# A change to a kernel

A Trainium2 kernel in raw Bass. Each change is traced through the code before it is run; then its result is given, and at the end why.

## The inputs

From the reference program:

~~~python
kernel_name = 'mk_decoder_preln_d1_seqx_r4_a8ff14'
~~~

The reference program's inputs, by name, type and shape:

~~~text
x: float32 [8, 512, 256]
ctx_1024: float32 [8, 512, 256]
L0_attn_Wqkv: float32 [256, 768]
L0_attn_bqkv: float32 [768]
L0_attn_Wln: float32 [256, 256]
L0_attn_bln: float32 [256]
L0_xattn_Wq: float32 [1024, 256]
L0_xattn_bq: float32 [1024]
L0_xattn_Wk: float32 [1024, 256]
L0_xattn_bk: float32 [1024]
L0_xattn_Wv: float32 [1024, 256]
L0_xattn_bv: float32 [1024]
L0_xattn_Wo: float32 [256, 1024]
L0_xattn_bo: float32 [256]
L0_ffn_router_w: float32 [256, 16]
L0_ffn_router_b: float32 [16]
L0_ffn_w1: float32 [16, 256, 512]
L0_ffn_b1: float32 [16, 512]
L0_ffn_w2: float32 [16, 512, 256]
L0_ffn_b2: float32 [16, 256]
~~~

## The kernel

This version passes the check below. Parts that the changes do not touch are left out, as marked.

~~~python
from contextlib import ExitStack
import numpy as np
import concourse.bass as bass
from concourse import mybir
F32 = mybir.dt.float32
F32R = mybir.dt.float32r
BF16 = mybir.dt.bfloat16
I32 = mybir.dt.int32
ACT = mybir.ActivationFunctionType
ALU = mybir.AluOpType
AX = mybir.AxisListType
P = 128
B, S, D = 8, 512, 256
N_TILES = S // P
KC = D // P
# ... lines 16 to 18 left out
E, TOPK, FF = 16, 4, 512
# ... lines 20 to 23 left out
RT = ROWS // P
# ... lines 25 to 41 left out
ID, GATE = D, D + 1
# ... lines 43 to 46 left out
GATE_AT = (0, 32, 64)
NY, NT, NT_AT, MORE_TAILS, Y_AT, MORE_Y = 3, 5, 15, 4, 18, 3
assert NY == GROUP
X_BUFS = 4
# ... lines 51 to 64 left out
    def of(self, event):
        assert self.order[self.given] == event, (self.sem, self.order[self.given], event)
        self.given += 1
        return self.sem
# ... lines 69 to 71 left out
    def wait_ge(self, signal, event, when=True):
        if when and self.passed.get(id(signal), 0) < signal.value[event]:
            self.engine.wait_ge(signal.sem, signal.value[event])
            self.passed[id(signal)] = signal.value[event]
class Phase:
    def __init__(self, nc, stack, sems, name):
        self.nc, self.stack, self.sems, self.name = nc, stack, sems, name
    def sb(self, name, shape, dtype=F32):
        return self.stack.enter_context(self.nc.sbuf_tensor(f"{self.name}_{name}", shape, dtype))
    def bank(self, name):
        return self.stack.enter_context(self.nc.psum_tensor(f"{self.name}_{name}", [P, 512], F32))
    def banks(self, name, n):
        return self.stack.enter_context(self.nc.psum_tensor(f"{self.name}_{name}", [P, n, 512], F32))
    def counts(self, name, events):
        return Signal(self.nc, self.sems, f"{self.name}_{name}", events)
    def landed(self, name, events):
        return Signal(self.nc, self.sems, f"{self.name}_{name}", events, 16)
# ... lines 89 to 91 left out
        self.cT0, self.xT0 = cT0, xT0
        self.ident, self.power = sb("ident", [P, P]), sb("power", [P, N_TILES])
        self.xn, self.x1_0, self.ctx32 = sb("xn", [P, N_TILES, D]), sb("x1_0", [P, N_TILES, D]), sb("ctx32", [P, KC, S])
        self.bqT, self.bkT, self.bvT = (sb(name, [P, PAIRS]) for name in ("bqT", "bkT", "bvT"))
# ... lines 96 to 108 left out
        self.x_in = [sb(f"x{i}", [P, RT, PAY]) for i in range(2)]
# ... lines 110 to 115 left out
class Tables:
# ... lines 117 to 131 left out
    def late_slots(self, dve, w, done, ident, number):
        n = N_HALVES + 1
        one, group, groups = (self.scr.rearrange("p i e -> p (i e)")[:, i * E:i * E + n] for i in (0, 2, 4))
        owner, before, row, some, half, unit, used = (self.of_tile[:, i:i + 1] for i in range(7))
        mult, add, sub = ALU.mult, ALU.add, ALU.subtract
# ... lines 137 to 153 left out
    def count_late(self, dve, w, done, kept, count):
        one, given, cum, taken, halves, cum_halves = (self.scr[:, i, :] for i in range(6))
        mult, add, sub = ALU.mult, ALU.add, ALU.subtract
# ... lines 157 to 185 left out
    def find_late_owners(self, dve, w, done, kept):
        one, tiles, cum, taken, halves, cum_halves = (self.scr[:, i, :] for i in range(6))
        owner, before, row, some, half, unit, used = (self.of_tile[:, i:i + 1] for i in range(7))
        mult, add, sub = ALU.mult, ALU.add, ALU.subtract
# ... lines 190 to 200 left out
        dve.tensor_tensor(used, before, owner, op=sub).then_inc(done.of("filled"), 1)
# ... lines 202 to 209 left out
        dve.tensor_tensor(cum_halves, cum_halves, cum, op=sub).then_inc(done.of("cum_more"), 1)
        dve.tensor_tensor(halves, halves, tiles, op=sub).then_inc(done.of("more"), 1)
# ... lines 212 to 219 left out
        dve.tensor_reduce(owner, hit, AX.X, add).then_inc(done.of("owner"), 1)
        dve.tensor_tensor(tiles, hit, tiles, op=mult).then_inc(done.of("hit_tiles"), 1)
        w.wait_ge(done, "hit_tiles")
        dve.tensor_reduce(before, tiles, AX.X, add).then_inc(done.of("before"), 1)
        dve.tensor_scalar(some, owner, float(E), None, ALU.is_lt).then_inc(done.of("some"), 1)
        dve.tensor_tensor(behind[:, 0:1], one[:, 0:1], hit[:, 0:1], op=sub).then_inc(done.of("first"), 1)
        dve.tensor_tensor(behind[:, 1:E], hit[:, 0:E - 1], hit[:, 1:E], op=sub).then_inc(done.of("behind"), 1)
# ... lines 227 to 229 left out
        dve.tensor_reduce(used, taken, AX.X, add).then_inc(done.of("used"), 1)
        dve.tensor_tensor(owner, owner, some, op=mult).then_inc(done.of("owner_some"), 1)
    def find_late_rows(self, dve, w, done, ahead):
        owner, before, row, some, half, unit, used = (self.of_tile[:, i:i + 1] for i in range(7))
        mult, add, sub = ALU.mult, ALU.add, ALU.subtract
        of_kind = self.scr[:, 5, 0:UNUSED_KINDS]
        w.wait_ge(done, "owner_some")
        dve.tensor_tensor(row, row, before, op=sub).then_inc(done.of("row"), 1)
# ... lines 238 to 251 left out
        dve.tensor_tensor(row, row, before, op=sub).then_inc(done.of("row_past"), 1)
        w.wait_ge(done, "row_past")
        dve.scalar_tensor_tensor(row, row, some, before, op0=mult, op1=add).then_inc(done.of("row_some"), 1)
# ... lines 255 to 272 left out
            dve.tensor_tensor(routing["landed"][back - 1][:, SURE_TILES:MOE_TILES], adds, ahead.landed_before[:, one_back], op=ALU.add
                              ).then_inc(done.of(("landed", back)), 1)
    def count_tiles(self, dve, w, done, count):
        one, tiles, cum = (self.scr[:, i, :] for i in range(3))
        mult, add, sub = ALU.mult, ALU.add, ALU.subtract
# ... lines 278 to 288 left out
        for at, (first, n) in LATE_W2:
# ... lines 290 to 299 left out
    def find_owners(self, dve, w, done, number):
        one, tiles, cum, hit = (self.scr[:, i, :] for i in range(4))
        owner, before, row, some, meets_1, meets_2, used = (self.of_tile[:, i:i + 1] for i in range(7))
        mult, add, sub = ALU.mult, ALU.add, ALU.subtract
# ... lines 304 to 306 left out
        dve.tensor_reduce(owner, hit, AX.X, add).then_inc(done.of("owner"), 1)
        dve.tensor_tensor(tiles, hit, tiles, op=mult).then_inc(done.of("hit_tiles"), 1)
        w.wait_ge(done, "hit_tiles")
        dve.tensor_reduce(before, tiles, AX.X, add).then_inc(done.of("before"), 1)
    def find_rows(self, dve, w, done, number, kept):
        cum = self.scr[:, 2, :]
        owner, before, row, some, meets_1, meets_2, used = (self.of_tile[:, i:i + 1] for i in range(7))
        mult, add, sub = ALU.mult, ALU.add, ALU.subtract
        w.wait_ge(done, "before")
        dve.tensor_tensor(row, number[:], before, op=sub).then_inc(done.of("row"), 1)
# ... lines 317 to 327 left out
        dve.tensor_tensor(kept.used[:, 1:E], cum[:, 1:E], cum[:, 0:E - 1], op=sub).then_inc(done.of("part"), 1)
# ... lines 329 to 338 left out
            dve.tensor_tensor(routing["landed"][back - 1][:, back:n], bank[0:1, (1 + back) * P + back:(1 + back) * P + n],
                              ahead.landed_before[:, 0:n - back], op=ALU.add).then_inc(done.of(("landed", back)), 1)
def split3(a, b):
    (ah, al), (bh, bl) = a, b
    return ((al, bh), (ah, bl), (ah, bh))
def f32(ap):
    return ap.bitcast(F32)
def row_of(vector, n):
    return vector.rearrange("(a n) -> a n", a=1).broadcast_to([P, n])
# ... lines 348 to 351 left out
def first_attention(nc, sems, d, x1_dram, W, ahead, routing):
    with ExitStack() as stack:
        p = Phase(nc, stack, sems, "a1")
        sb, signal, landed = p.sb, p.counts, p.landed
        cols = lambda name, n=D: sb(name, [P, N_TILES, n])
        pair = lambda name, shape: tuple(sb(f"{name}_{part}", shape, F32R) for part in ("hi", "lo"))
# ... lines 358 to 360 left out
        wln32, wvT32 = (chunk_in[:, i * KC * D:(i + 1) * KC * D].rearrange("p (k n) -> p k n", k=KC) for i in range(2))
        Wall = pair("wall", [P, KC, 3 * D])
        Wln, WvT, kvl = (pair(name, [P, KC, D]) for name in ("wln", "wvT", "kvl"))
        last_row, last_of_v = sb("last_row", [P, 512]), sb("last_of_v", [P, KC])
        bvT, bln = sb("bvT", [P, KC]), sb("bln", [P, D])
        w_mean = sb("w_mean", [P, KC, 2])
        x_in = [cols(f"x{i}") for i in range(X_BUFS)]
        x1 = [x1_both[:, i, :].rearrange("p (t c) -> p t c", c=D) for i in range(2)]
        stage = x1_both[:].rearrange("p i n -> p (i n)")[:, 0:KC * 512].rearrange("p (k n) -> p k n", k=KC)
        stats, mv = sb("ln_stats", [P, N_TILES, 6]), sb("ln_mv", [P, N_TILES, 2])
        rstd = sb("ln_rstd", [P, N_TILES])
        ones, half = sb("ones", [P, 2]), sb("half", [P, N_TILES])
# ... lines 373 to 379 stand in the diff
        s4, qf = [sb(f"s4_{i}", [P, N_TILES]) for i in range(2)], sb("qf", [P, N_TILES])
        k4, k2s = cols("k4"), [pair(f"k2s{i}", [P, N_TILES, D]) for i in range(2)]
        knorm, k4_rows = sb("knorm", [P, KC]), sb("k4_rows", [P, 2, D])
        T = [p.bank(f"T{i}") for i in range(2)]
        work = [p.bank(f"work{i}") for i in range(4)]
        KV, NB = p.bank("KV"), p.bank("NB")
        chunks = [(name, c) for name in W for c in range(KC)]
        batches, inputs = list(range(B)), list(range(B + 1))
        halves = [(b, u) for b in batches for u in range(2)]
        tiles = [(b, t) for b in batches for t in range(N_TILES)]
# ... lines 390 to 407 stand in the diff
        work_pe, work_ev = signal("work_pe", turns), signal("work_ev", [key for key in turns if key[0] != "qk"])
        v_hi, v_lo = signal("v_hi", halves), signal("v_lo", halves)
        squared = signal("squared", [(b, t, part) for b, t in tiles for part in ("k", "q", "q4")])
        s2_eps, s2_inv = (signal(n, halves) for n in ("s2_eps", "s2_inv"))
# ... lines 412 to 419 left out
        chunk_scaled = signal("chunk_scaled", [i for i, (name, _) in enumerate(chunks) if name == "WqT"])
        chunk_hi, chunk_lo = signal("chunk_hi", range(len(chunks))), signal("chunk_lo", range(len(chunks)))
        x1_back, ctx_in, ctx_hi, ctx_lo = landed("x1_back", [0]), landed("ctx_in", [0]), signal("ctx_hi", [0]), signal("ctx_lo", [0])
        small_in = landed("small_in", ["bqT", "bkT", "bvT", "bo", "rw", "rb"])
        b2_zero, b2_in = signal("b2_zero", [0]), landed("b2_in", range(len(GATE_AT)))
        b2_ready, halves_set = signal("b2_ready", ["cast", "hi", "lo"]), signal("halves_set", [0])
        mask_set, bq_scaled, bo_added = signal("mask_set", ["fill", "identb", "maskb"]), signal("bq_scaled", [0]), signal("bo_added", [0])
        x_of = lambda b: x_in[b % X_BUFS] if b < B else ahead.x1_0
        chunk_of = lambda b: b - 1 if 1 <= b <= len(chunks) else None
        def sync(sp):
            w = Waits(sp)
            load = lambda b: sp.dma_start(x_in[b % X_BUFS][:], d['x'][b].rearrange("(t p) c -> p t c", p=P)
# ... lines 432 to 445 stand in the diff
            w.wait_ge(b2_zero, 0)
            for i, at in enumerate(GATE_AT):
                sp.dma_start(b2[at:at + E], d['b2']).then_inc(b2_in.of(i), 16)
            for name, tile in (("bq", ahead.bqT), ("bk", ahead.bkT), ("bv", ahead.bvT)):
                sp.dma_start(tile[:], d[name].rearrange("(k p) -> p k", p=P), allow_slow_non_contiguous=True
                             ).then_inc(small_in.of(name + "T"), 16)
            sp.dma_start(ahead.bo, row_of(d['bo'], D)).then_inc(small_in.of("bo"), 16)
            sp.dma_start(ahead.rw[:], rows('router_w')).then_inc(small_in.of("rw"), 16)
            sp.dma_start(ahead.rb[:], row_of(d['router_b'], E)).then_inc(small_in.of("rb"), 16)
            for b in range(B + 1):
                k = chunk_of(b + 1)
                if k is not None:
                    name, c = chunks[k]
                    w.wait_ge(w_lo, "wvT")
                    w.wait_ge(chunk_lo, k - 1, k >= 1)
                    sp.dma_start(chunk_in, d[name][c * P:(c + 1) * P, :]).then_inc(chunk_loaded.of(k), 16)
                if b == len(chunks):
                    w.wait_ge(chunk_lo, len(chunks) - 1)
                    sp.dma_start(ahead.ctx32[:], rows_of_ctx(0)).then_inc(ctx_in.of(0), 16)
                if b == 4:
                    w.wait_ge(x1_stored[0], 0)
                    sp.dma_start(ahead.x1_0[:], x1_dram[0]).then_inc(x1_back.of(0), 16)
# ... lines 468 to 471 left out
                if b >= 1:
                    sp.dma_start(x1_dram[b - 1], x1[(b - 1) % 2][:]).then_inc(x1_stored[(b - 1) % 2].of(b - 1), 16)
        def tensor(pe, project_early):
            w = Waits(pe)
            def turn(key):
                i = turn_at[key]
                before = turns[i - 4] if i >= 4 else None
                if before is not None and before[0] == "qk":
                    w.wait_ge(squared, (*before[1:], "q"))
                elif before is not None:
                    w.wait_ge(work_ev, before)
                return bank_of(key)
            def transpose_x(b):
                w.wait_ge(x_norm, b)
                for c in range(KC):
                    w.wait_ge(sqT_hi, (b - 2, c), b >= 2)
                    w.wait_ge(sqT_lo, (b - 2, c), b >= 2)
                    w.wait_ge(xT_lo, (b - 1, c), b == 1)
                    for t in range(N_TILES):
                        m = pe.transpose(T[c][:, t * P:(t + 1) * P], xn[:, t, c * P:(c + 1) * P], ident[:])
                    m.then_inc(xT_pe.of((b, c)), 1)
            def combine_weights():
                w.wait_ge(w_lo, "wvT")
                for c in range(KC):
                    for k in range(KC):
                        for i, (a, ww) in enumerate(split3(WvT, Wln)):
                            m = pe.matmul(KV[:, c * D:(c + 1) * D], a[:, k, c * P:(c + 1) * P], ww[:, k, :],
                                          start=(k == 0 and i == 0), stop=(k == KC - 1 and i == 2))
                m.then_inc(vl_pe.of("weight"), 1)
            def project_qk(b, *ts):
                w.wait_ge(xT_hi, (b, KC - 1))
                w.wait_ge(xT_lo, (b, KC - 1))
# ... lines 504 to 534 stand in the diff
                        w.wait_ge(squared, (done, N_TILES - 1, "q4"))
                        w.wait_ge(xT_hi, (b, c))
                        w.wait_ge(xT_lo, (b, c))
                        for t in range(N_TILES):
                            m = pe.transpose(T[c][:, t * P:(t + 1) * P], sq_q[done % 2][:, t, c * P:(c + 1) * P], ident[:])
# ... lines 540 to 568 left out
                else:
                    w.wait_ge(work_ev, ("vl", B - 1, 1))
                    project_early("project_v", (0, 0))
                if done >= 0:
# ... lines 573 to 576 left out
                    for u in range(2):
                        bank = turn(("y", done, u))
                        for t in (2 * u, 2 * u + 1):
                            for c in range(KC):
                                for i, (a, ww) in enumerate(split3(sqT, kvl)):
                                    m = pe.matmul(bank[:, (t % 2) * D:(t % 2 + 1) * D], a[:, c, t * P:(t + 1) * P],
                                                  ww[:, c, :], start=(c == 0 and i == 0),
                                                  stop=(c == KC - 1 and i == 2))
                        m.then_inc(work_pe.of(("y", done, u)), 1)
# ... lines 586 to 595 stand in the diff
                w.wait_ge(k2_lo, (b - 1, u), b >= 1)
                w.wait_ge(k4_ev, (b - 1, u), b >= 1)
                for t in (2 * u, 2 * u + 1):
                    w.wait_ge(work_pe, ("qk", b, t))
                    act.activation(sq_k[:, t, :], bank_of(("qk", b, t))[:, D:512], ACT.Square, accum_out=s2[b % 2][:, t, 1:2]
                                   ).then_inc(squared.of((b, t, "k")), 1)
                    act.activation(sq_q[b % 2][:, t, :], bank_of(("qk", b, t))[:, 0:D], ACT.Square, accum_out=s2[b % 2][:, t, 0:1]
                                   ).then_inc(squared.of((b, t, "q")), 1)
                    w.wait_ge(squared, (b, t, "q"))
                    act.activation(sq4[:], sq_q[b % 2][:, t, :], ACT.Square, accum_out=s4[b % 2][:, t:t + 1]
                                   ).then_inc(squared.of((b, t, "q4")), 1)
            def split_v(b, u):
                w.wait_ge(work_pe, ("vl", b, u))
                w.wait_ge(kv_pe, b - 2, b >= 2)
                act.activation(v[b % 2][0][:, 2 * u:2 * u + 2, :], bank_of(("vl", b, u))[:].rearrange("p (t c) -> p t c", c=D), ACT.Copy
                               ).then_inc(v_hi.of((b, u)), 1)
            def split_k(b, u):
                w.wait_ge(s2_inv, (b, u))
                w.wait_ge(kv_pe, b - 2, b >= 2)
                for t in (2 * u, 2 * u + 1):
                    i = act.activation(k2s[b % 2][0][:, t, :], sq_k[:, t, :], ACT.Copy, scale=s2[b % 2][:, t, 1:2])
                i.then_inc(k2_hi.of((b, u)), 1)
            def fourth(b, u):
                w.wait_ge(k4_sum, b - 1, b >= 1)
# ... lines 620 to 636 stand in the diff
            w.wait_ge(bvT_in, "in")
# ... lines 638 to 649 stand in the diff
                if done >= 0:
                    fourth(done, 1)
                    w.wait_ge(work_pe, ("y", done - 1, 1) if done >= 1 else None, done >= 1)
                    for c in range(KC):
                        w.wait_ge(sqT_pe, (done, c))
                        act.activation(sqT[0][:, c, :], T[c][:], ACT.Copy).then_inc(sqT_hi.of((done, c)), 1)
                if b < B:
                    split_k(b, 0)
                    fourth(b, 0)
                k = chunk_of(b)
                if k is not None:
# ... lines 661 to 663 left out
                    act.activation(W[name][0][:, c, :], chunk_in, ACT.Copy).then_inc(chunk_hi.of(k), 1)
                if b == len(chunks) + 1:
                    w.wait_ge(ctx_in, 0)
                    act.activation(ahead.cT0[0][:], ahead.ctx32[:], ACT.Copy).then_inc(ctx_hi.of(0), 1)
                if done >= 0:
                    w.wait_ge(kv_pe, done)
                    w.wait_ge(kn_inv, done)
                    w.wait_ge(work_pe, ("y", done - 1, 1) if done >= 1 else None, done >= 1)
                    for c in range(KC):
                        act.activation(kvl[0][:, c, :], (KV, NB)[c][:, 0:D], ACT.Copy, scale=knorm[:, c:c + 1]
                                       ).then_inc(kvl_hi.of((done, c)), 1)
                if b < B:
                    square(b, 1)
                    transpose_x(b + 1)
                    split_v(b, 1)
                    split_k(b, 1)
        def vector(dve):
# ... lines 681 to 689 stand in the diff
                for t in range(N_TILES):
                    i = dve.bn_aggr(mv[:, t, :], stats[:, t, :])
                i.then_inc(x_mv.of(b), 1)
                w.wait_ge(x_mv, b)
                dve.tensor_scalar(rstd[:], mv[:, :, 1], LN_EPS, None, add).then_inc(x_var.of(b), 1)
            def normalise(b):
                w.wait_ge(x_rstd, b)
                w.wait_ge(xT_pe, (b - 1, KC - 1), b >= 1)
                n = D - 1 if b < B else D
                for t in range(N_TILES):
# ... lines 700 to 709 stand in the diff
                w.wait_ge(kv_pe, b - 2, b >= 2)
                dve.tensor_tensor(v[b % 2][1][:, ts, :], taken, f32(v[b % 2][0][:, ts, :]), op=sub).then_inc(v_lo.of((b, u)), 1)
                w.wait_ge(x_biased, b)
                dve.tensor_tensor(x_in[b % X_BUFS][:, ts, :], taken, x_in[b % X_BUFS][:, ts, :], op=add).then_inc(work_ev.of(("vl", b, u)), 1)
            def invert(b, u):
                ts = slice(2 * u, 2 * u + 2)
                inv = s2[b % 2]
                w.wait_ge(squared, (b, 2 * u + 1, "q4"))
                dve.tensor_scalar(inv[:, ts, :], inv[:, ts, :], EPS_SUM, None, add).then_inc(s2_eps.of((b, u)), 1)
                w.wait_ge(s2_eps, (b, u))
                dve.reciprocal(inv[:, ts, :], inv[:, ts, :]).then_inc(s2_inv.of((b, u)), 1)
# ... lines 721 to 724 left out
            def split_k(b, u):
                w.wait_ge(kv_pe, b - 2, b >= 2)
                w.wait_ge(k2_hi, (b, u))
                for t in (2 * u, 2 * u + 1):
                    i = dve.scalar_tensor_tensor(k2s[b % 2][1][:, t, :], sq_k[:, t, :], s2[b % 2][:, t, 1:2], f32(k2s[b % 2][0][:, t, :]), op0=mult, op1=sub)
                i.then_inc(k2_lo.of((b, u)), 1)
            def weigh_q(b):
# ... lines 732 to 736 left out
                dve.tensor_scalar(r[:], r[:], EPS_NORM, float(S) ** 0.5, ALU.max, mult).then_inc(s4_b.of(b), 1)
# ... lines 738 to 742 left out
            def take_y(b, u):
                w.wait_ge(work_ev, ("vl", b, u))
                w.wait_ge(qf_ev, b)
                w.wait_ge(x1_stored[b % 2], b - 2, b >= 2)
                w.wait_ge(work_pe, ("y", b, u))
                for t in (2 * u, 2 * u + 1):
                    i = dve.scalar_tensor_tensor(x1[b % 2][:, t, :], bank_of(("y", b, u))[:, (t % 2) * D:(t % 2 + 1) * D],
                                                 qf[:, t:t + 1], x_in[b % X_BUFS][:, t, :], op0=mult, op1=add)
                i.then_inc(work_ev.of(("y", b, u)), 1)
            def get_b2_ready():
# ... lines 753 to 755 left out
                hi_rows, lo_rows = slice(0, GATE_AT[2]), slice(GATE_AT[2], P)
                dve.tensor_copy(ahead.b2s[hi_rows, :], b2[hi_rows]).then_inc(b2_ready.of("hi"), 1)
                dve.tensor_tensor(ahead.b2s[lo_rows, :], b2[lo_rows], f32(b2_hi[lo_rows]), op=sub).then_inc(b2_ready.of("lo"), 1)
            def repeat_halves():
                w.wait_ge(mask_set, "maskb")
                for odd in range(2):
                    for half_ in range(2):
                        mine, theirs = slice(HD * odd, HD * odd + HD), slice(HD * half_, HD * half_ + HD)
                        dve.tensor_copy(ahead.ident_of[mine, half_, :], identb[theirs])
                        i = dve.tensor_copy(ahead.mask_of[mine, half_, :], maskb[theirs])
# ... lines 766 to 792 stand in the diff
            w.wait_ge(v_last, "neg")
            for k in range(KC):
# ... lines 795 to 809 stand in the diff
                    take_vl(b, 0)
                if done >= 0:
                    add_fourth(done)
                if b == 1:
# ... lines 814 to 816 left out
                if done >= 0:
                    w.wait_ge(work_pe, ("y", done - 1, 1) if done >= 1 else None, done >= 1)
                    for c in range(KC):
                        w.wait_ge(sqT_hi, (done, c))
                        dve.tensor_tensor(sqT[1][:, c, :], T[c][:], f32(sqT[0][:, c, :]), op=sub).then_inc(sqT_lo.of((done, c)), 1)
                if 1 <= b < B:
                    normalise(b + 1)
# ... lines 824 to 836 left out
                if done >= 0:
                    w.wait_ge(kn_inv, done)
                    for c in range(KC):
                        w.wait_ge(kvl_hi, (done, c))
                        dve.scalar_tensor_tensor(kvl[1][:, c, :], (KV, NB)[c][:, 0:D], knorm[:, c:c + 1],
                                                 f32(kvl[0][:, c, :]), op0=mult, op1=sub).then_inc(kvl_lo.of((done, c)), 1)
# ... lines 843 to 852 left out
        def gpsimd(pool):
            w = Waits(pool)
            def find_mean(b):
                w.wait_ge(x_var, b)
                pool.tensor_tensor(rstd[:], rstd[:], power[:], op=ALU.pow).then_inc(x_rstd.of(b), 1)
            def add_bln(b):
                w.wait_ge(bln_in, "in")
                w.wait_ge(x_loaded[b % X_BUFS], b)
# ... lines 861 to 901 left out
            for b in range(B + 1):
# ... lines 903 to 909 left out
                if k is not None:
                    name, c = chunks[k]
                    hi, lo = (x[:, c, :] for x in W[name])
                    w.wait_ge(chunk_hi, k)
                    w.wait_ge(k2_lo, (b, 0))
                    pool.tensor_tensor(lo, chunk_in, f32(hi), op=ALU.subtract).then_inc(chunk_lo.of(k), 1)
                if b == len(chunks) + 1:
                    w.wait_ge(ctx_hi, 0)
                    pool.tensor_tensor(ahead.cT0[1][:], ahead.ctx32[:], f32(ahead.cT0[0][:]), op=ALU.subtract).then_inc(ctx_lo.of(0), 1)
# ... lines 919 to 936 left out
TURNS = (((0, (0,)),), ((0, (1, 3)),), ((1, (0,)),), ((1, (1, 3)),), ((0, (2,)), (1, (2,))))
# ... lines 938 to 957 left out
def attention_plan():
    plan = [("begin", None), ("project_k", 0), ("project_v", (0, 0)), ("project_q", 0), ("project_v", (0, 1))]
    high_w2, low_w2 = ((lambda *mine, step=step: [(step, e_) for e_ in mine]) for step in ("high_w2", "low_w2"))
    for n in range(B * PAIRS + 1):
        b, p = divmod(n, PAIRS)
        done, coming = b - 1, b + 1
        turns = [("turn", (n - 1, i)) for i in range(len(TURNS))] if n >= 1 else []
# ... lines 965 to 1021 left out
        for step, at in steps:
# ... lines 1023 to 1028 left out
def cross_attention(nc, sems, spent, d, x1_dram, x1_stored, out, rows_dram, routing, W, projecting, ahead, kept, hold, plan):
    with ExitStack() as stack:
        p = Phase(nc, stack, sems, "xa")
        sb, signal, landed = p.sb, p.counts, p.landed
        upper = lambda name, shape: projecting.enter_context(nc.sbuf_tensor(f"xa_{name}", shape, F32R, side="right"))
        oT = tuple(sb(f"oT_{part}", [P, PAIRS // 2, S], F32R) for part in ("hi", "lo"))
        Wo = tuple(sb(f"Wo_{part}", [P, PAIRS, D], F32R) for part in ("hi", "lo"))
        cols = lambda n: sb(n, [P, N_TILES, D])
        ident, xn, ctx32, power = ahead.ident, ahead.xn, ahead.ctx32, ahead.power
        bqT, bkT, bvT, bo, rw, rb = ahead.bqT, ahead.bkT, ahead.bvT, ahead.bo, ahead.rw, ahead.rb
# ... lines 1039 to 1046 left out
        xT = ahead.xT0
# ... lines 1048 to 1064 left out
        own = lambda name, shape, dtype=F32: heads.enter_context(nc.sbuf_tensor(f"xa_{name}", shape, dtype))
# ... lines 1066 to 1088 left out
        turns = [(n, i) for n in pairs for i in range(len(TURNS))]
# ... lines 1090 to 1127 left out
        bank_of, turn = {}, 0
        freed_by, alone_after, last_alone = [], {}, (s_exp, (B * PAIRS - 1, 1, 1))
        for step, at in plan:
# ... lines 1131 to 1183 left out
        def tensor(pe, w, step, at):
# ... lines 1185 to 1270 left out
            elif step == "turn":
                n, turn = at
# ... lines 1273 to 1282 left out
            elif step == "weigh":
                pair = at
# ... lines 1285 to 1355 left out
        def scalar(act, w, step, at):
# ... lines 1357 to 1382 left out
            elif step == "soften":
# ... lines 1384 to 1388 left out
                for odd in range(2):
                    for i in ROWS_OF[blk]:
                        col, width = SCORE_COL[i], (i + 1) * P
                        m = act.activation(prob[n % 2][:, odd, PROB_AT[i]:PROB_AT[i] + width],
                                           SB[slot[at]][:, odd, col:col + width], ACT.Exp,
                                           bias=nmax[n % 2][:, i, odd:odd + 1], accum_out=sums[n % 2][:, i, odd:odd + 1])
                    m.then_inc(s_exp.of((n, blk, odd)), 1)
            elif step == "turn":
                n, turn = at
# ... lines 1398 to 1458 left out
        def vector(dve, w, step, at):
# ... lines 1460 to 1478 left out
            if step == "lower_ctx":
                b = at
                hi, lo = cT[b % 2]
# ... lines 1482 to 1493 left out
            elif step == "lower_x":
                b, c = at
                hi, lo = xT
# ... lines 1497 to 1529 left out
            elif step == "output":
                b, g, u = at
                ts, x = slice(2 * u, 2 * u + 2), x1[b % 2]
# ... lines 1533 to 1567 left out
                dve.tensor_reduce(red[:], pr, AX.X, ALU.add).then_inc(r_dve.of((b, "sum")), 1)
# ... lines 1569 to 1589 left out
            elif step == "weigh_gates":
# ... lines 1591 to 1600 left out
                dve.tensor_tensor(gate, pr, over_columns(red[:], E), op=ALU.mult).then_inc(r_dve.of((b, "weight")), 1)
# ... lines 1602 to 1604 left out
                hi, lo, again = (gates[:, :, at_:at_ + E] for at_ in GATE_AT)
# ... lines 1606 to 1619 left out
            elif step == "add_b2":
                b, u = at
                ts = slice(2 * u, 2 * u + 2)
# ... lines 1623 to 1710 left out
def experts(nc, sems, d, rows_dram, out, routing, held, ahead, kept, gone):
    with ExitStack() as stack:
        p = Phase(nc, stack, sems, "ex")
        sb, signal, landed = p.sb, p.counts, p.landed
# ... lines 1715 to 1719 left out
        xT_of, w1_of, h_of = (lambda i, name=name, shape=shape: two(f"{name}{i}", shape) for name, shape in
# ... lines 1721 to 1729 left out
        x_in = [*kept.x_in, *(xn3[:].rearrange("p (i a) c -> p i a c", a=RT)[:, i] for i in range(2))]
        w1, xT = [w1_of(0), w1_1], [xT_of(0), xT1]
# ... lines 1732 to 1758 left out
        x_loaded = [landed(f"x_loaded{i}", [j for j in tiles if buffer_of[j] == i]) for i in range(MORE)]
# ... lines 1760 to 1862 left out
        def scalar(act, w, step, j):
# ... lines 1864 to 1896 left out
            elif step == "results":
# ... lines 1898 to 1904 left out
                for a in range(rt(j)):
                    w.wait_ge(y_pe, (j, a))
                    act.activation(y[y_at(j)][:, a, :], YB[a][:, 0:D], ACT.Copy,
                                   scale=tail_of(j)[:, a, bass.ds(own + GATE - D, 1)]).then_inc(y_ev.of((j, a)), 1)
# ... lines 1909 to 1985 left out
            "landed": [sb(f"landed{i}", [1, MOE_TILES], I32) for i in range(2)],
            "first_row": sb("first_row", [1, MOE_TILES], I32)}
def decoder_layer(nc, d, out):
    with ExitStack() as stack:
# ... lines 1990 to 1993 left out
        W = {name: tuple(projecting.enter_context(nc.sbuf_tensor(f"{name}_{part}", [P, KC, INNER], F32R, side="right"))
                         for part in ("hi", "lo")) for name in ("WkT", "WqT", "WvT")}
        cT0, xT0 = (tuple(projecting.enter_context(nc.sbuf_tensor(f"ahead_{name}_{part}", [P, KC, S], F32R, side="right"))
                          for part in ("hi", "lo")) for name in ("cT0", "xT0"))
        routing = routing_tiles(nc, stack)
        ahead = Ahead(nc, stack, cT0, xT0)
# ... lines 2000 to 2078 left out
~~~

## The check

Each version is built for the chip and then run in the instruction-level simulator with its race detector on. The run must end, and the outputs must be finite and agree with the reference within bounds. A version can fail by a data race, a semaphore race, a deadlock, NaN or inf, wrong values, a read of memory that it has not written, or a refusal by the build. The simulator fills memory that was never written with NaN and refuses most reads of bytes that still belong to an earlier tile. The race detector takes semaphore waits and drains, with what follows from them, as order. Queue order serves between TensorE's matmuls and transposes, except in the row-tile case below; on another engine it does not order a compute instruction's write after an earlier compute instruction's read, whatever the distance. It also counts as data races, when nothing orders them, two engines on one PSUM bank and 32-partition quadrant, reads included; two matmuls from different row tiles of one tiling mode into one bank and quadrant; and two Pool instructions in which different Q7 cores both read or both write the same 16 partitions, the cores being counted from each operand's start partition. A wait on an engine's compute instruction covers its earlier compute instructions. Most reads of SBUF or PSUM bytes last written under another tensor's name are refused, padding included.

## Change 1, to the kernel above

~~~diff
--- before.py
+++ after.py
@@ -373,7 +373,7 @@
         identb, maskb = sb("identb", [P, P], BF16), sb("maskb", [P, P], BF16)
         b2, b2_hi = sb("b2", [P, D]), sb("b2_hi", [P, D], F32R)
         warm = sb("warm", [P, N_TILES])
-        xT, sqT = ahead.xT0, pair("sqT", [P, KC, S])
+        xT_of, sqT = lambda b: ahead.cT0 if b == 1 else ahead.xT0, pair("sqT", [P, KC, S])
         v = [pair(f"v{i}", [P, N_TILES, D]) for i in range(2)]
         sq_q, sq_k, sq4 = [cols(f"sq_q{i}") for i in range(2)], cols("sq_k"), sb("sq4", [P, D])
         s2 = [sb(f"s2_{i}", [P, N_TILES, 2]) for i in range(2)]
@@ -390,18 +390,22 @@
         blocks, in_blocks = ([(b, c) for b in bs for c in range(KC)] for bs in (batches, inputs))
         turns = []
         for b in range(B + 1):
-            turns += [at for u in range(2) for at in (("qk", b, 2 * u), ("qk", b, 2 * u + 1), ("vl", b, u))] if b < B else []
+            turns += [at for u in range(2) for at in (("qk", b, 2 * u), ("qk", b, 2 * u + 1), ("vl", b, u))] if 1 <= b < B else []
+            turns += [("qk", 0, t) for t in range(N_TILES)] + [("vl", 0, u) for u in range(2)] if b == 0 else []
             turns += [("y", b - 1, u) for u in range(2)] if b >= 1 else []
         turn_at = {key: i + 2 * (key[:2] == ("y", B - 1)) for i, key in enumerate(turns)}
         bank_of = lambda key: work[turn_at[key] % 4]
         const = signal("const", ["zero", "ident", "one"])
         ones_set = signal("ones_set", ["power", "ones", "half"])
-        wqkv_in, wln_in, wvT_in = landed("wqkv_in", ["last_row", "upper", "lower", "between", "bias"]), landed("wln_in", ["in"]), landed("wvT_in", ["in"])
+        upper_in, lower_in = landed("upper_in", ["last_row", "upper"]), landed("lower_in", ["lower", "between", "bias"])
+        wln_in, wvT_in = landed("wln_in", ["in"]), landed("wvT_in", ["in"])
         bvT_in, bln_in = landed("bvT_in", ["in"]), landed("bln_in", ["in"])
-        w_mean_of, w_less, v_last = signal("w_mean_of", ["sum", "neg"]), signal("w_less", range(KC)), signal("v_last", ["neg"])
+        upper_mean, lower_mean = signal("upper_mean", ["neg"]), signal("lower_mean", ["sum", "neg"])
+        w_less, v_last = signal("w_less", range(KC)), signal("v_last", ["neg"])
         w_hi, w_lo = (signal(n, [*(("qk", c) for c in range(KC)), "wln", "wvT"]) for n in ("w_hi", "w_lo"))
         vl_pe, vl_hi, vl_lo = (signal(n, ["weight"]) for n in ("vl_pe", "vl_hi", "vl_lo"))
         x_loaded = [landed(f"x_loaded{i}", batches[i::X_BUFS]) for i in range(X_BUFS)]
+        front_loaded = landed("front_loaded", [0])
         x_stats, x_mv, x_var = (signal(n, inputs) for n in ("x_stats", "x_mv", "x_var"))
         x_rstd, x_norm = signal("x_rstd", inputs), signal("x_norm", inputs)
         xT_pe, xT_hi, xT_lo = (signal(n, in_blocks) for n in ("xT_pe", "xT_hi", "xT_lo"))
@@ -432,14 +436,17 @@
                                           ).then_inc(x_loaded[b % X_BUFS].of(b), 16)
             rows = lambda name: d[name].rearrange("(k p) n -> p k n", p=P)
             rows_of_ctx = lambda b: d['ctxT'][b].rearrange("(k p) s -> p k s", p=P)
-            load(0)
-            sp.dma_start(last_row[:], row_of(d['Wqkv'][D - 1, 0:512], 512)).then_inc(wqkv_in.of("last_row"), 16)
-            sp.dma_start(stage[:, 0, :], d['Wqkv'][0:P, 0:512]).then_inc(wqkv_in.of("upper"), 16)
-            sp.dma_start(stage[0:P - 16, 1, :], d['Wqkv'][P:D - 16, 0:512]).then_inc(wqkv_in.of("lower"), 16)
-            sp.dma_start(stage[P - 16:P - 1, 1, :], d['Wqkv'][D - 16:D - 1, 0:512]).then_inc(wqkv_in.of("between"), 16)
-            sp.dma_start(stage[P - 1:P, 1, :], d['bqkv'][0:512].rearrange("(a n) -> a n", a=1)).then_inc(wqkv_in.of("bias"), 16)
+            for ts, signal_ in ((slice(0, 2), front_loaded), (slice(2, N_TILES), x_loaded[0])):
+                sp.dma_start(x_in[0][:, ts, :], d['x'][0].rearrange("(t p) c -> p t c", p=P)[:, ts, :]).then_inc(signal_.of(0), 16)
+            sp.dma_start(last_row[:], row_of(d['Wqkv'][D - 1, 0:512], 512)).then_inc(upper_in.of("last_row"), 16)
+            sp.dma_start(stage[:, 0, :], d['Wqkv'][0:P, 0:512]).then_inc(upper_in.of("upper"), 16)
+            sp.dma_start(stage[0:P - 16, 1, :], d['Wqkv'][P:D - 16, 0:512]).then_inc(lower_in.of("lower"), 16)
+            sp.dma_start(stage[P - 16:P - 1, 1, :], d['Wqkv'][D - 16:D - 1, 0:512]).then_inc(lower_in.of("between"), 16)
+            sp.dma_start(stage[P - 1:P, 1, :], d['bqkv'][0:512].rearrange("(a n) -> a n", a=1)).then_inc(lower_in.of("bias"), 16)
             sp.dma_start(wln32[:], rows('Wln')).then_inc(wln_in.of("in"), 16)
             sp.dma_start(wvT32[:], rows('WvT1')).then_inc(wvT_in.of("in"), 16)
+            sp.dma_start(bvT[:], d['bqkv'][512:768].rearrange("(k p) -> p k", p=P),
+                         allow_slow_non_contiguous=True).then_inc(bvT_in.of("in"), 16)
             sp.dma_start(bln[:], row_of(d['bln'], D)).then_inc(bln_in.of("in"), 16)
             load(1)
             load(2)
@@ -504,31 +511,44 @@
                 for t in ts:
                     bank = turn(("qk", b, t))
                     for c in range(KC):
-                        w.wait_ge(w_lo, ("qk", c))
-                        for i, (a, ww) in enumerate(split3(xT, Wall)):
+                        for i, (a, ww) in enumerate(split3(xT_of(b), Wall)):
                             m = pe.matmul(bank[:], a[:, c, t * P:(t + 1) * P], ww[:, c, 0:512], start=(c == 0 and i == 0),
                                           stop=(c == KC - 1 and i == 2))
                     m.then_inc(work_pe.of(("qk", b, t)), 1)
+            def project_first_qk(*ts):
+                banks = [turn(("qk", 0, t)) for t in ts]
+                for c in range(KC):
+                    w.wait_ge(xT_hi, (0, c))
+                    w.wait_ge(w_lo, ("qk", c))
+                    w.wait_ge(xT_lo, (0, c))
+                    for t, bank in zip(ts, banks):
+                        for i, (a, ww) in enumerate(split3(xT_of(0), Wall)):
+                            m = pe.matmul(bank[:], a[:, c, t * P:(t + 1) * P], ww[:, c, 0:512], start=(c == 0 and i == 0),
+                                          stop=(c == KC - 1 and i == 2))
+                        if c == KC - 1:
+                            m.then_inc(work_pe.of(("qk", 0, t)), 1)
             def project_vl(b, u):
                 w.wait_ge(vl_hi, "weight")
                 w.wait_ge(vl_lo, "weight")
                 bank = turn(("vl", b, u))
                 for t in (2 * u, 2 * u + 1):
                     for c in range(KC):
-                        for i, (a, ww) in enumerate(split3(xT, Wall)):
+                        for i, (a, ww) in enumerate(split3(xT_of(b), Wall)):
                             m = pe.matmul(bank[:, (t % 2) * D:(t % 2 + 1) * D], a[:, c, t * P:(t + 1) * P], ww[:, c, 512:768],
                                           start=(c == 0 and i == 0), stop=(c == KC - 1 and i == 2))
                 m.then_inc(work_pe.of(("vl", b, u)), 1)
             w.wait_ge(const, "one")
             transpose_x(0)
-            for b in range(B + 1):
+            project_first_qk(0, 1)
+            combine_weights()
+            project_qk(0, 2, 3)
+            project_vl(0, 0)
+            transpose_x(1)
+            project_vl(0, 1)
+            for b in range(1, B + 1):
                 done = b - 1
                 if b < B:
-                    project_qk(b, 0)
-                if b == 0:
-                    combine_weights()
-                if b < B:
-                    project_qk(b, 1)
+                    project_qk(b, 0, 1)
                     project_vl(b, 0)
                 if done >= 0:
                     for c in range(KC):
@@ -586,10 +606,10 @@
         def scalar(act):
             w = Waits(act)
             def transpose_x(b):
-                w.wait_ge(work_pe, ("vl", b - 1, 1) if b >= 1 else None, b >= 1)
+                w.wait_ge(work_pe, ("vl", b - 1, 1) if b >= 2 else None, b >= 2)
                 for c in range(KC):
                     w.wait_ge(xT_pe, (b, c))
-                    act.activation(xT[0][:, c, :], T[c][:], ACT.Copy).then_inc(xT_hi.of((b, c)), 1)
+                    act.activation(xT_of(b)[0][:, c, :], T[c][:], ACT.Copy).then_inc(xT_hi.of((b, c)), 1)
             def square(b, u):
                 w.wait_ge(sqT_pe, (b - 2, KC - 1), b >= 2)
                 w.wait_ge(qf_ev, b - 2, b >= 2)
@@ -620,17 +640,22 @@
                 for t in (2 * u, 2 * u + 1):
                     i = act.activation(k4[:, t, :], sq_k[:, t, :], ACT.Square, scale=s2[b % 2][:, t, 1:2])
                 i.then_inc(k4_ev.of((b, u)), 1)
-            act.dma_start(bvT[:], d['bqkv'][512:768].rearrange("(k p) -> p k", p=P),
-                          allow_slow_non_contiguous=True).then_inc(bvT_in.of("in"), 16)
             w.wait_ge(ones_set, "power")
             act.activation(warm[:], power[:], ACT.Identity)
-            transpose_x(0)
-            w.wait_ge(w_mean_of, "neg")
             for c in range(KC):
+                if c == 0:
+                    w.wait_ge(w_less, 0)
+                    for j in range(2):
+                        js = slice(j * D, (j + 1) * D)
+                        i = act.activation(Wall[0][:, 0, js], stage[:, 0, js], ACT.Identity, scale=-1.0 / D, accum_out=w_mean[:, 0, j:j + 1])
+                    i.then_inc(upper_mean.of("neg"), 1)
+                w.wait_ge((upper_mean, lower_mean)[c], "neg")
                 for j in range(2):
                     js = slice(j * D, (j + 1) * D)
                     i = act.activation(Wall[0][:, c, js], stage[:, c, js], ACT.Identity, bias=w_mean[:, c, j:j + 1])
                 i.then_inc(w_hi.of(("qk", c)), 1)
+                if c == 0:
+                    transpose_x(0)
             w.wait_ge(wln_in, "in")
             act.activation(Wln[0][:], wln32, ACT.Copy).then_inc(w_hi.of("wln"), 1)
             w.wait_ge(v_last, "neg")
@@ -638,12 +663,19 @@
             for k in range(KC):
                 act.activation(WvT[0][:, k, 0:D - 1], wvT32[:, k, 0:D - 1], ACT.Identity, bias=last_of_v[:, k:k + 1])
             act.activation(WvT[0][:, :, D - 1], bvT[:], ACT.Copy).then_inc(w_hi.of("wvT"), 1)
-            for b in range(B + 1):
+            square(0, 0)
+            w.wait_ge(vl_pe, "weight")
+            act.activation(Wall[0][:, :, 512:768], KV[:].rearrange("p (k n) -> p k n", k=KC), ACT.Copy
+                           ).then_inc(vl_hi.of("weight"), 1)
+            square(0, 1)
+            transpose_x(1)
+            split_v(0, 0)
+            split_v(0, 1)
+            split_k(0, 0)
+            fourth(0, 0)
+            split_k(0, 1)
+            for b in range(1, B + 1):
                 done = b - 1
-                if b == 0:
-                    w.wait_ge(vl_pe, "weight")
-                    act.activation(Wall[0][:, :, 512:768], KV[:].rearrange("p (k n) -> p k n", k=KC), ACT.Copy
-                                   ).then_inc(vl_hi.of("weight"), 1)
                 if b < B:
                     square(b, 0)
                     split_v(b, 0)
@@ -681,9 +713,11 @@
             w = Waits(dve)
             sub, add, mult = ALU.subtract, ALU.add, ALU.mult
             def find_mean(b):
-                w.wait_ge(x_loaded[b % X_BUFS] if b < B else x1_back, b % B)
+                w.wait_ge(front_loaded, 0, b == 0)
+                w.wait_ge(x_loaded[b % X_BUFS] if b < B else x1_back, b % B, b >= 1)
                 w.wait_ge(x_norm, b - 1, b >= 1)
                 for t in range(N_TILES):
+                    w.wait_ge(x_loaded[0], 0, b == 0 and t == 2)
                     i = dve.bn_stats(stats[:, t, :], x_of(b)[:, t, :])
                 i.then_inc(x_stats.of(b), 1)
                 w.wait_ge(x_stats, b)
@@ -700,10 +734,11 @@
                     i = dve.tensor_scalar(xn[:, t, 0:n], x_of(b)[:, t, 0:n], mv[:, t, 0:1], rstd[:, t:t + 1], sub, mult)
                 i.then_inc(x_norm.of(b), 1)
             def transpose_x(b):
-                w.wait_ge(work_pe, ("vl", b - 1, 1) if b >= 1 else None, b >= 1)
+                w.wait_ge(work_pe, ("vl", b - 1, 1) if b >= 2 else None, b >= 2)
                 for c in range(KC):
                     w.wait_ge(xT_hi, (b, c))
-                    dve.tensor_tensor(xT[1][:, c, :], T[c][:], f32(xT[0][:, c, :]), op=sub).then_inc(xT_lo.of((b, c)), 1)
+                    hi, lo = xT_of(b)
+                    dve.tensor_tensor(lo[:, c, :], T[c][:], f32(hi[:, c, :]), op=sub).then_inc(xT_lo.of((b, c)), 1)
             def take_vl(b, u):
                 ts, taken = slice(2 * u, 2 * u + 2), bank_of(("vl", b, u))[:].rearrange("p (t c) -> p t c", c=D)
                 w.wait_ge(v_hi, (b, u))
@@ -766,27 +801,30 @@
                 i.then_inc(halves_set.of(0), 1)
                 w.wait_ge(small_in, "rb")
                 dve.tensor_scalar(ahead.bqT[:], ahead.bqT[:], HD ** -0.5, None, mult).then_inc(bq_scaled.of(0), 1)
-            find_mean(0)
-            normalise(0)
-            w.wait_ge(wqkv_in, "bias")
-            dve.tensor_tensor(stage[:, 0, :], stage[:, 0, :], last_row[:], op=sub).then_inc(w_less.of(0), 1)
-            dve.tensor_tensor(stage[0:P - 1, 1, :], stage[0:P - 1, 1, :], last_row[0:P - 1], op=sub).then_inc(w_less.of(1), 1)
-            w.wait_ge(w_less, KC - 1)
-            dve.tensor_reduce(w_mean[:], stage[:, :, 0:512].rearrange("p k (j n) -> p k j n", j=2), AX.X, add
-                              ).then_inc(w_mean_of.of("sum"), 1)
-            w.wait_ge(w_mean_of, "sum")
-            dve.tensor_scalar(w_mean[:], w_mean[:], -1.0 / D, None, mult).then_inc(w_mean_of.of("neg"), 1)
-            transpose_x(0)
-            w.wait_ge(wvT_in, "in")
-            dve.tensor_scalar(last_of_v[:], wvT32[:, :, D - 1], -1.0, None, mult).then_inc(v_last.of("neg"), 1)
-            w.wait_ge(w_mean_of, "neg")
-            for c in range(KC):
+            def lower_qk(c):
+                w.wait_ge((upper_mean, lower_mean)[c], "neg")
                 w.wait_ge(w_hi, ("qk", c))
                 for j in range(2):
                     js = slice(j * D, (j + 1) * D)
                     i = dve.scalar_tensor_tensor(Wall[1][:, c, js], stage[:, c, js], w_mean[:, c, j:j + 1],
                                              f32(Wall[0][:, c, js]), op0=add, op1=sub)
                 i.then_inc(w_lo.of(("qk", c)), 1)
+            find_mean(0)
+            w.wait_ge(upper_in, "upper")
+            dve.tensor_tensor(stage[:, 0, :], stage[:, 0, :], last_row[:], op=sub).then_inc(w_less.of(0), 1)
+            normalise(0)
+            w.wait_ge(lower_in, "bias")
+            dve.tensor_tensor(stage[0:P - 1, 1, :], stage[0:P - 1, 1, :], last_row[0:P - 1], op=sub).then_inc(w_less.of(1), 1)
+            lower_qk(0)
+            w.wait_ge(w_less, 1)
+            dve.tensor_reduce(w_mean[:, 1, :], stage[:, 1, 0:512].rearrange("p (j n) -> p j n", j=2), AX.X, add
+                              ).then_inc(lower_mean.of("sum"), 1)
+            w.wait_ge(lower_mean, "sum")
+            dve.tensor_scalar(w_mean[:, 1, :], w_mean[:, 1, :], -1.0 / D, None, mult).then_inc(lower_mean.of("neg"), 1)
+            transpose_x(0)
+            w.wait_ge(wvT_in, "in")
+            dve.tensor_scalar(last_of_v[:], wvT32[:, :, D - 1], -1.0, None, mult).then_inc(v_last.of("neg"), 1)
+            lower_qk(1)
             w.wait_ge(w_hi, "wln")
             dve.tensor_tensor(Wln[1][:], wln32, f32(Wln[0][:]), op=sub).then_inc(w_lo.of("wln"), 1)
             w.wait_ge(w_hi, "wvT")
@@ -795,15 +833,20 @@
                 dve.scalar_tensor_tensor(WvT[1][:, k, 0:D - 1], wvT32[:, k, 0:D - 1], last_of_v[:, k:k + 1], f32(WvT[0][:, k, 0:D - 1]), op0=add, op1=sub)
             dve.tensor_tensor(WvT[1][:, :, D - 1], bvT[:], f32(WvT[0][:, :, D - 1]), op=sub).then_inc(w_lo.of("wvT"), 1)
             find_mean(1)
-            for b in range(B + 1):
+            invert(0, 0)
+            w.wait_ge(vl_hi, "weight")
+            dve.tensor_tensor(Wall[1][:, :, 512:768], KV[:].rearrange("p (k n) -> p k n", k=KC),
+                              f32(Wall[0][:, :, 512:768]), op=sub).then_inc(vl_lo.of("weight"), 1)
+            normalise(1)
+            transpose_x(1)
+            take_vl(0, 0)
+            split_k(0, 0)
+            take_vl(0, 1)
+            invert(0, 1)
+            split_k(0, 1)
+            for b in range(1, B + 1):
                 done = b - 1
                 if b < B:
-                    if b == 0:
-                        w.wait_ge(vl_hi, "weight")
-                        dve.tensor_tensor(Wall[1][:, :, 512:768], KV[:].rearrange("p (k n) -> p k n", k=KC),
-                                          f32(Wall[0][:, :, 512:768]), op=sub).then_inc(vl_lo.of("weight"), 1)
-                        normalise(1)
-                if 1 <= b < B:
                     find_mean(b + 1)
                 if b < B:
                     invert(b, 0)
~~~

### Trace

1. Hunks in order.
- `xT` becomes `xT_of(b)`: `ahead.cT0` for b=1, `ahead.xT0` otherwise.
- `turns`: batch 0 runs qk0..qk3, vl0, vl1. `wqkv_in` splits into `upper_in`/`lower_in`, `w_mean_of` into `upper_mean`/`lower_mean`, and `front_loaded` is new.
- SP: x[0] arrives in two DMAs; the `bvT` load moves from ACT to SP.
- PE: `project_first_qk`, batch 0 unrolled, `w_lo` waits gone from `project_qk`.
- ACT: mean of weight chunk 0 by `accum_out`, batch 0 unrolled, `transpose_x` waits only from b=2.
- DVE: `find_mean` split wait, `lower_qk(c)`, chunk 1 mean, batch 0 unrolled.

2. Does the new `turns` order agree with the issue order on PE? Indices: qk(0,0..3)=0..3, vl(0,0)=4, vl(0,1)=5, qk(1,0)=6, qk(1,1)=7, vl(1,0)=8, qk(1,2)=9, qk(1,3)=10, vl(1,1)=11, y(0,0)=12, y(0,1)=13. PE issues `project_first_qk(0, 1)`, `project_qk(0, 2, 3)`, `project_vl(0, 0)`, `project_vl(0, 1)`, so the `of` assertions hold. Batch 0 still has six entries, so indices from 6 on are unchanged, b=8 included.

3. Work bank reuse. vl(0,0) takes bank 0 after `squared (0,0,"q")`; the "k" square precedes it on ACT and is covered. vl(0,1) takes bank 1 after (0,1,"q"). qk(1,0) and qk(1,1) take banks 2 and 3 after (0,2) and (0,3). vl(1,0) returns to bank 0 after `work_ev ("vl",0,0)`, which DVE signals after waiting for `v_hi`, so ACT's read is covered too. No bank has two engines unordered.

4. Does interleaving c over two tiles break accumulation? qk(0,0) sits in bank 0 and qk(0,1) in bank 1. Each start flag, at c=0 and i=0, clears only its own bank, as the Trainium skill's PSUM page describes the zero region. The c=1 matmuls add to set bits. Both sums are complete when `work_pe` is incremented.

5. Operands of `project_first_qk`. For each c PE waits `xT_hi`, `w_lo`, `xT_lo`; `lower_qk` waits `w_hi`, so the high part is covered. Later `project_qk` calls no longer wait on `w_lo`, yet PE has already waited for both chunks. `combine_weights` uses bank KV, separate from the work banks.

6. First mean. ACT waits `w_less 0`, then writes `Wall[0][:, 0, js]` as a throwaway with `scale=-1.0 / D` and `accum_out=w_mean[:, 0, j:j + 1]`. The sum is of -x/D over 256 columns, the negative mean that the old reduce and multiply gave. The scalar-engine tables page says the accumulator adds fp32 results, so F32R rounding of the output does not enter. `upper_mean` is incremented on j=1 and covers j=0; ACT itself waits for it before reading the bias and overwriting `Wall[0]`. DVE waits for it in `lower_qk(0)`. `w_mean` is F32, and the engine and operands match `square`'s form.

7. Stage and DMA order. `upper_in "upper"` is value 32, covering `last_row`. `lower_in "bias"` is 48, covering rows 0..111, 112..126 and 127. DVE reduces chunk 1 after `w_less 1`; row 127 came by DMA and is covered. ACT reads chunk 1 after `lower_mean "neg"`, which inherits these waits. DVE's negation follows `lower_mean "sum"`. DVE writes only `w_mean[:, 1, :]`, disjoint from ACT's column.

8. Split load of x[0]. Tiles 0 and 1 are under `front_loaded`, 2 and 3 under `x_loaded[0]`. `find_mean(0)` waits for the first, then the second at t=2. Could Pool's `add_bln(0)`, which prints waits for only `bln_in` and `x_loaded`, change tiles 0 and 1 before the front DMA lands? Its remaining lines are left out. The bias is added in place, though, and DVE's `normalise` must read raw x first, so the passing code needs an order after `x_norm(0)`; that order carries `front_loaded`. The suspicion rests on that necessity, not on a printed wait.

9. cT0 as x[1] transposed. ACT writes `cT0[0]` and DVE `cT0[1]` with no earlier reader, so dropping the b=1 wait is sound. PE reads them in batch 1. The context overwrites them at `b == len(chunks) + 1` = 7; by then ACT has passed `work_pe ("vl",1,1)` in `transpose_x(2)`, and Pool waits `ctx_hi`. The name stays the same and every byte is rewritten. For b=2, xT0 is rewritten after vl(1,1), later than all batch 0 reads.

10. T banks. PE `transpose_x(1)` waits `xT_lo (0, c)` per bank, which follows `xT_hi`. Overwriting `xn` in `normalise(1)` waits `xT_pe (0,1)`. The squares of batch 0 enter T after `xT_hi` and `xT_lo` of batch 1.

11. Startup cycle? ACT: `w_less 0`, w_hi(qk,0), hi parts of x[0] (need `x_norm 0`), then `lower_mean`. DVE: w_less 0, normalise(0), w_less 1, `lower_qk(0)` (needs w_hi(qk,0), already issued), `lower_mean`, `transpose_x(0)`, `lower_qk(1)`. ACT's `lower_mean` wait precedes only w_hi(qk,1) and what follows it on ACT, which DVE needs later. `x_norm 0` does not depend on ACT. No cycle.

12. Batch 0 cycle? ACT `square(0,0)` needs only qk(0,0) and qk(0,1); DVE `invert(0,0)` follows. ACT vl_hi, DVE vl_lo, PE project_vl(0,0), DVE normalise(1), PE transpose_x(1), ACT hi, DVE lo. ACT then issues both `split_v`, and `split_k(0,0)` has its `s2_inv`. ACT's `split_k(0,1)` waits `invert(0,1)`; DVE reaches it after `k2_hi (0,0)` and `v_hi (0,1)`, both earlier on ACT. Pool must give `x_rstd(1)`; in the old order DVE needed it before `invert(0,0)`, so no new dependence arises. `x_biased(0)` was likewise needed without later batches. It drains.

13. Signal orders: `squared`, `s2_eps`, `k2_hi`, `k2_lo`, `v_hi`, `work_ev` all get (0,0) before (0,1). `k4_ev (0,1)` comes from `fourth(done, 1)` at b=1 as before. Whether left-out PE or DVE lines held a further b=0 step is not visible; double-buffered `v` with the b-2 wait fits `kv_pe 0` being made at b=1.

14. Reads of `bvT` on ACT keep `bvT_in`; DVE's follows w_hi "wvT". Three more semaphores are taken; the total cannot be formed from the printed lines. No SBUF tensor is added.

15. Weighing: no printed fault. The riskiest new access is x[1]'s write into cT0 and its later overwrite, closed by `w.wait_ge(work_pe, ("vl", b - 1, 1) if b >= 2 else None, b >= 2)` at b=2. Residual risks are the semaphore count and the unseen lines of `add_bln`. The forecast is a pass.

Verdict before the run: it passes the check (chance of passing: 83 in 100).

### Result

The version passed the check. It also gave the right result on a Trainium2 chip.

## Why change 1 passed

A near version failed with a semaphore race:

~~~text
SemaphoreRace: DVE (I-22479) waits for semaphore $103 a1_wqkv_in >= 32, which can be met by SP (I-31856) (incremented it to 16), SP (I-31857) (incremented it to 32) and also by SP (I-31859) (incremented it to 64), SP (I-31860) (incremented it to 80): on hardware the wait may pass after either.
~~~

From that version to this one (the hunks that bear on the fault; one other is left out):

~~~diff
--- before.py
+++ after.py
@@ -398,5 +398,6 @@
         const = signal("const", ["zero", "ident", "one"])
         ones_set = signal("ones_set", ["power", "ones", "half"])
-        wqkv_in, wln_in, wvT_in = landed("wqkv_in", ["last_row", "upper", "lower", "between", "bias"]), landed("wln_in", ["in"]), landed("wvT_in", ["in"])
+        upper_in, lower_in = landed("upper_in", ["last_row", "upper"]), landed("lower_in", ["lower", "between", "bias"])
+        wln_in, wvT_in = landed("wln_in", ["in"]), landed("wvT_in", ["in"])
         bvT_in, bln_in = landed("bvT_in", ["in"]), landed("bln_in", ["in"])
         upper_mean, lower_mean = signal("upper_mean", ["neg"]), signal("lower_mean", ["sum", "neg"])
@@ -438,9 +439,9 @@
             for ts, signal_ in ((slice(0, 2), front_loaded), (slice(2, N_TILES), x_loaded[0])):
                 sp.dma_start(x_in[0][:, ts, :], d['x'][0].rearrange("(t p) c -> p t c", p=P)[:, ts, :]).then_inc(signal_.of(0), 16)
-            sp.dma_start(last_row[:], row_of(d['Wqkv'][D - 1, 0:512], 512)).then_inc(wqkv_in.of("last_row"), 16)
-            sp.dma_start(stage[:, 0, :], d['Wqkv'][0:P, 0:512]).then_inc(wqkv_in.of("upper"), 16)
-            sp.dma_start(stage[0:P - 16, 1, :], d['Wqkv'][P:D - 16, 0:512]).then_inc(wqkv_in.of("lower"), 16)
-            sp.dma_start(stage[P - 16:P - 1, 1, :], d['Wqkv'][D - 16:D - 1, 0:512]).then_inc(wqkv_in.of("between"), 16)
-            sp.dma_start(stage[P - 1:P, 1, :], d['bqkv'][0:512].rearrange("(a n) -> a n", a=1)).then_inc(wqkv_in.of("bias"), 16)
+            sp.dma_start(last_row[:], row_of(d['Wqkv'][D - 1, 0:512], 512)).then_inc(upper_in.of("last_row"), 16)
+            sp.dma_start(stage[:, 0, :], d['Wqkv'][0:P, 0:512]).then_inc(upper_in.of("upper"), 16)
+            sp.dma_start(stage[0:P - 16, 1, :], d['Wqkv'][P:D - 16, 0:512]).then_inc(lower_in.of("lower"), 16)
+            sp.dma_start(stage[P - 16:P - 1, 1, :], d['Wqkv'][D - 16:D - 1, 0:512]).then_inc(lower_in.of("between"), 16)
+            sp.dma_start(stage[P - 1:P, 1, :], d['bqkv'][0:512].rearrange("(a n) -> a n", a=1)).then_inc(lower_in.of("bias"), 16)
             sp.dma_start(wln32[:], rows('Wln')).then_inc(wln_in.of("in"), 16)
             sp.dma_start(wvT32[:], rows('WvT1')).then_inc(wvT_in.of("in"), 16)
@@ -809,8 +811,8 @@
                 i.then_inc(w_lo.of(("qk", c)), 1)
             find_mean(0)
-            w.wait_ge(wqkv_in, "upper")
+            w.wait_ge(upper_in, "upper")
             dve.tensor_tensor(stage[:, 0, :], stage[:, 0, :], last_row[:], op=sub).then_inc(w_less.of(0), 1)
             normalise(0)
-            w.wait_ge(wqkv_in, "bias")
+            w.wait_ge(lower_in, "bias")
             dve.tensor_tensor(stage[0:P - 1, 1, :], stage[0:P - 1, 1, :], last_row[0:P - 1], op=sub).then_inc(w_less.of(1), 1)
             lower_qk(0)
~~~

The easiest place to break was the early wait for the upper weight half. DVE now starts on `stage[:, 0, :]` before the lower half is awaited, while SP has issued all five DMAs without waiting between them.

In the near version all five counted on `wqkv_in`, and DVE waited for "upper", value 32. The message says SP's increments to 64 and 80 can also meet that wait. `last_row` or `stage[:, 0, :]` might then not have landed. The rule is in the message and in the Trainium skill's DMA page: each DMA adds its 16 in parts from up to 16 engines, so a partial total across DMAs in flight does not say which have landed.

Here `upper_in` carries only "last_row" and "upper", so `w.wait_ge(upper_in, "upper")` asks for 32 of 32. `lower_in` carries three, and "bias" asks for 48 of 48. Neither can be met by another transfer. The kernel before the change shared one semaphore safely because its only printed wait was for "bias", 80 of 80.

The x[0] load is split by the same rule: `front_loaded` serves tiles 0 and 1, `x_loaded[0]` tiles 2 and 3.

The trace in hindsight. Step 7 decided it: values 32 and 48 are right and are the full totals of `upper_in` and `lower_in`. It never said that a partial total would race, though, so the reason for the split was missed and step 15 ranked the cT0 reuse as riskiest.

Step 6 is false in "the engine and operands match `square`'s form": `square` uses `ACT.Square`, no scale, into F32 tiles, and reads a PSUM bank in two of its three calls and SBUF `sq_q` in the third. The new line reads SBUF `stage` with `ACT.Identity` and `scale=-1.0 / D` into F32R `Wall[0]`. The pass settles that the form is accepted.

Step 8 rested on left-out `add_bln` lines, and steps 13 and 14 left unseen steps and the semaphore total open. The pass settles these for the check.

To carry over. When a change moves a wait earlier, to a middle event of a semaphore shared by several DMAs in flight, check that every increment on it that the wait does not count is ordered after the wait or after the increments that the wait counts; otherwise a later DMA's increments can meet it.
